# A change to a kernel

A Trainium2 kernel in raw Bass. Each change is traced through the code before it is run; then its result is given, and at the end why.

## The inputs

The reference program's inputs, by name, type and shape:

~~~text
x: float32 [4, 1024, 256]
ctx_1024: float32 [4, 77, 256]
L0_xattn_W: float32 [256, 256]
L0_xattn_b: float32 [256]
L0_ffn_w_router: float32 [256, 8]
L0_ffn_w1: float32 [8, 256, 1024]
L0_ffn_b1: float32 [8, 1024]
L0_ffn_w2: float32 [8, 1024, 256]
L0_ffn_b2: float32 [8, 256]
L1_xattn_Wk: float32 [256, 256]
L1_xattn_Wv: float32 [256, 256]
L1_xattn_bv: float32 [256]
L1_xattn_Wq: float32 [256, 256]
L1_xattn_bq: float32 [256]
L1_xattn_Wo: float32 [256, 256]
L1_xattn_bo: float32 [256]
L1_ffn_w_gate: float32 [1024, 256]
L1_ffn_w_up: float32 [1024, 256]
L1_ffn_w_down: float32 [256, 1024]
~~~

## The kernel

This version passes the check below. Parts that the changes do not touch are left out, as marked.

~~~python
from contextlib import ExitStack
import concourse.bass as bass
from concourse import mybir
ALU = mybir.AluOpType
ACT = mybir.ActivationFunctionType
AX = mybir.AxisListType
F32 = mybir.dt.float32
F16 = mybir.dt.float16
BF16 = mybir.dt.bfloat16
I32 = mybir.dt.int32
U32 = mybir.dt.uint32
P = 128
B, S, D = 4, 1024, 256
M = 77
E, TOP, H = 8, 2, 1024
KD, KH = D // P, H // P
# ... lines 17 to 23 stand in the diff
LN_EPS = 1e-5
Q_EPS = 1e-5
STAGES = 4
MAGIC = 1.5 * 2.0 ** 23
class Order:
    def __init__(self, eng, sem):
        self.eng, self.sem, self.n = eng, sem, 0
    def did(self, instruction):
        self.n += 1
        instruction.then_inc(self.sem, 1)
    def sync(self):
        if self.n:
            self.eng.wait_ge(self.sem, self.n)
    def clear(self):
        self.sync()
        self.eng.sem_clear(self.sem)
        self.n = 0
def build(nc, x, ctx_in, w0, b0, wr, w1, b1, w2, b2, wk, wv, bv, wq, bq, wo, bo, wg, wu, wd, out):
# ... lines 42 to 44 left out
    sent = nc.dram_tensor("sent", (E * REGION, 2 * D), F16, kind="Internal").ap()
    made = nc.dram_tensor("made", (NBLK * BLK, D), F32, kind="Internal").ap()
    tern_kept = nc.dram_tensor("tern_kept", (3, P, H // P * D), BF16, kind="Internal").ap()
    with ExitStack() as keep:
        def sb(name, shape, dt, stack=keep):
            return stack.enter_context(nc.sbuf_tensor(name, shape, dt))
        def sem(name):
            return keep.enter_context(nc.semaphore(name))
        def pair(name):
            return [sem(f"{name}{s}") for s in range(ST)]
        def pair_sb(name, shape, dt, stack):
            return [sb(f"{name}{s}", shape, dt, stack) for s in range(ST)]
        ps = keep.enter_context(nc.psum_tensor("ps", [P, 8, 512], F32))
        ident = sb("ident", [P, P], F32)
        ident16 = sb("ident16", [P, P], F16)
# ... lines 60 to 62 left out
        before = sb("before", [P, P], BF16)
# ... lines 64 to 78 left out
        block_expert = sb("block_expert", [1, NBLK + 1], I32)
        block_row = sb("block_row", [1, NBLK + 1], I32)
        pad_row = sb("pad_row", [1, E], I32)
        bnum = sb("bnum", [1, NBLK + 1], F32)
# ... lines 83 to 87 left out
        w1h = sb("w1h", [P, E * KD, H], F16, s12)
        w1l = sb("w1l", [P, E * KD, H], F16, s12)
        w2h = sb("w2h", [P, E * KH, D], F16, s12)
# ... lines 91 to 95 left out
        w2l = sb("w2l", [P, E * KH, D], F16, s12)
# ... lines 97 to 113 left out
        s1 = ExitStack()
        xa = pair_sb("xa", [P, TJ, D], F32, s1)
        xn = pair_sb("xn", [P, TJ, D], F32, s1)
        xT = pair_sb("xT", [P, KD, TJ * P], F32, s1)
        pr = pair_sb("pr", [P, TJ, M], F32, s1)
        prT = pair_sb("prT", [M, TJ * P], F32, s1)
        rows = pair_sb("rows", [P, TJ, 2 * D], F16, s1)
        stage = [sb(f"stage{n}", [P, 1024], F32, s1) for n in range(STAGES)]
        stat = pair_sb("stat", [P, TJ, 6], F32, s1)
        mv = pair_sb("mv", [P, TJ, 2], F32, s1)
        nt = pair_sb("nt", [P, 5, TJ], F32, s1)
        nmax = pair_sb("nmax", [P, TJ], F32, s1)
        esum = pair_sb("esum", [P, TJ], F32, s1)
        rinv = pair_sb("rinv", [P, TJ], F32, s1)
        pe_ = pair_sb("pe_", [P, TJ, E], F32, s1)
        top = pair_sb("top", [P, TJ, E], F32, s1)
        topi = pair_sb("topi", [P, TJ, E], U32, s1)
        ex2 = pair_sb("ex2", [P, TJ * TOP], F32, s1)
        hot = pair_sb("hot", [P, TJ * TOP, E], F32, s1)
        picks = pair_sb("picks", [P, TJ, E], BF16, s1)
        pri = pair_sb("pri", [P, TJ, E], BF16, s1)
# ... lines 135 to 141 stand in the diff
        st = ExitStack()
        sb("still_sent", [P, 12 * 1024], mybir.dt.uint8, st)
        cnt = sb("cnt", [P, E], F32, st)
        nb = sb("nb", [P, E], F32, st)
        cum = sb("cum", [P, E + 1], F32, st)
        yhot = sb("yhot", [P, TILES * TOP, E], F32, st)
        ybase = sb("ybase", [P, TILES * TOP], F32, st)
        bcmp = sb("bcmp", [1, NBLK + 1, E], F32, st)
        bcnt = sb("bcnt", [1, NBLK + 1, E], F32, st)
        bexp = sb("bexp", [1, NBLK + 1], F32, st)
# ... lines 152 to 163 stand in the diff
        s3 = ExitStack()
        gy = sb("gy", [P, TJ * TOP, D], F32, s3)
        y_idx = sb("y_idx", [P, TJ * TOP], U32, s3)
        y_wt = sb("y_wt", [P, TJ * TOP], F32, s3)
        xe = pair_sb("xe", [P, TJ, D], F32, s3)
        wgT = sb("wgT", [P, KD, H], BF16, s3)
        wuT = sb("wuT", [P, KD, H], BF16, s3)
        wdT = sb("wdT", [P, KH, D], BF16, s3)
# ... lines 172 to 191 left out
        hqT = pair_sb("hqT", [P, KH, P], BF16, s3)
# ... lines 193 to 195 left out
        consts_made, pool_order, vec_order = sem("consts_made"), sem("pool_order"), sem("vec_order")
        ctx_in_sem, weights_in = sem("ctx_loaded"), sem("weights_loaded")
        setup_mm, setup_out, act_order = sem("setup_mm"), sem("setup_out"), sem("act_order")
        stage_full, high_done, low_done = (
            [sem(f"{name}{n}") for n in range(STAGES)] for name in ("stage_full", "high_done", "low_done"))
        x_in, ln1, xT1_mm, xT1, score_mm, score_max, probs = (
            pair(n) for n in ("x_in", "ln1", "xT1_mm", "xT1", "score_mm", "score_max", "probs"))
        probsT_mm, probsT, attn_mm, x1_made, x1_out, ln2 = (
            pair(n) for n in ("probsT_mm", "probsT", "attn_mm", "x1_made", "x1_out", "ln2"))
        xT2_mm, xT2, logit_mm, logit_max, gates, picked, rank_mm, placed, rows_sent = (
            pair(n) for n in ("xT2_mm", "xT2", "logit_mm", "logit_max", "gates", "picked", "rank_mm",
                              "placed", "rows_sent"))
# ... lines 208 to 216 stand in the diff
            sem(n) for n in ("tern_sum", "tern_total", "tern_quant", "tern_T", "tern_out"))
        tern_saved, tern_back = sem("tern_saved"), [sem(f"tern_back{n}") for n in range(3)]
        y_in, pool_order3 = sem("y_in"), sem("pool_order3")
        x1_in, x2_made, ln3_guess, ln3_rstd, ln3, xT3_mm, xT3_made, score3_mm, score3_max, probs3 = (
            pair(n) for n in ("x1_in", "x2_made", "ln3_guess", "ln3_rstd", "ln3", "xT3_mm", "xT3_made",
                              "score3_mm", "score3_max", "probs3"))
        probsT3_mm, probsT3, attn3_mm, x3_made, ln4_guess, ln4_rstd, ln4, xq_made, xqT_mm, xqT_made = (
            pair(n) for n in ("probsT3_mm", "probsT3", "attn3_mm", "x3_made", "ln4_guess", "ln4_rstd", "ln4",
                              "xq_made", "xqT_mm", "xqT_made"))
        gate_mm, up_mm, relu_made, relu2_made, h_made, h_scale, h_round, hq_made, hqT_mm, hqT_made, down_mm = (
            sem(n) for n in ("gate_mm", "up_mm", "relu_made", "relu2_made", "h_made", "h_scale", "h_round", "hq_made",
                             "hqT_mm", "hqT_made", "down_mm"))
        xo_made, out_done = sem("xo_made"), pair("out_done")
        SMALL = 16 * 11
        SENT = 16 * TJ * TOP * B
        def bank_wide(s):
            return ps[:, 4 * s:4 * s + 2, :]
        def bank_c(s):
            return ps[:, 4 * s + 2, :]
        def bank_d(s):
            return ps[:, 4 * s + 3, :]
        def by_tile(ap, width):
            return ap.rearrange("p (j m) -> p j m", j=TJ)[:, :, 0:width]
        gate_ps = ps[:, 0:2, :].rearrange("p a n -> p (a n)")
        up_ps = ps[:, 2:4, :].rearrange("p a n -> p (a n)")
        turned_ps = ps[:, 4, :].bitcast(BF16)
        down_ps = ps[:, 5, 0:D]
        attn_ps = ps[:, 6:8, :]
        def phase1(unit, loop, start=None):
            if start:
                start()
            with loop(0, B - 1) as b:
                unit((b, 0), (b, 1), (b + 1, 0))
# ... lines 250 to 255 stand in the diff
            def nth(u, b=0):
                return (b + u // ST, u % ST) if not isinstance(b, int) or 0 <= b * ST + u < B * ST else None
            def unit_at(u, b=0):
                unit(*nth(u, b), nth(u - 1, b), nth(u + 1, b), nth(u + 2, b), nth(u + 3, b))
            unit_at(0)
            with loop(0, B - 2) as b:
                unit_at(1, b)
                unit_at(2, b)
            for u in range(B * ST - 3, B * ST):
                unit_at(u)
        def tile_no(b, s, j):
            return b * (ST * TJ) + (s * TJ + j)
        def token_rows(rows_ap, b, s):
            return rows_ap[bass.ds(b * S + s * TJ * P, TJ * P), :].rearrange("(j p) d -> p j d", p=P)
        def block_rows(rows_ap, row):
            return rows_ap[bass.ds(row, BLK), :].rearrange("(h p) c -> p h c", p=P)
        def stage_piece(n):
            return n // 4, n % 4 // 2, n % 2
        def weight_at(which, half, e):
            if which == 0:
                return bass.ds(e * KD + half, 1)
            return bass.ds(e * KH + half * (KH // 2), KH // 2)
        def staged(n, which):
            k = 1 if which == 0 else KH // 2
            return stage[n % STAGES][:].rearrange("p (k c) -> p k c", k=k)
        block = keep.enter_context(nc.Block())
        def pads(eng, experts):
            eng.wait_ge(zeros_made, 1)
            eng.wait_ge(pads_placed, 1)
            for e in experts:
                row = eng.value_load(pad_row[0:1, e:e + 1], min_val=0, max_val=E * REGION - BLK)
                eng.dma_start(block_rows(sent, row), zrow[:]).then_inc(pads_sent, 16)
        @block.sync
        def _(sp):
            for s in range(ST):
                sp.sem_inc(x1_out[s], 16)
            for n in range(STAGES):
                sp.sem_inc(low_done[n], 1)
            sp.dma_start(ctx_sb[:], ctx_in.rearrange("b m d -> m b d")).then_inc(ctx_in_sem, 16)
            for dst, src in ((w0_sb, w0), (wk_sb, wk), (wq_sb, wq), (wv_sb, wv), (wo_sb, wo), (wr_sb, wr)):
                sp.dma_start(dst[:], src.rearrange("(k p) d -> p k d", p=P)).then_inc(weights_in, 16)
# ... lines 297 to 310 left out
            def load_piece(b, n):
                e_off, which, half = stage_piece(n)
                sp.wait_ge(low_done[n % STAGES], b * (8 // STAGES) + n // STAGES + 1)
                if which == 0:
                    src = w1_p[bass.ds(b * 4 + e_off * 2 + half, 1)].rearrange("o p n -> p o n")
                else:
                    src = w2_p[bass.ds(b * 4 + e_off * 2 + half, 1)].rearrange("o p k n -> (o p) k n")
                sp.dma_start(staged(n, which), src).then_inc(stage_full[n % STAGES], 16)
# ... lines 319 to 329 left out
            def sp_start():
                for s in range(ST):
# ... lines 332 to 335 left out
            phase1(sp_unit, sp.Fori, sp_start)
            for s in range(ST):
                sp.wait_ge(x1_out[s], 16 * B + 16)
                sp.wait_ge(picked[s], B)
            pads(sp, range(0, E // 2))
            for s in range(ST):
                sp.wait_ge(rows_sent[s], SENT)
            for n in range(STAGES):
                sp.wait_ge(low_done[n], 8 // STAGES * B + 1)
# ... lines 345 to 364 stand in the diff
                sp.wait_ge(xo_made, tile_no(b, s, TJ - 1) + 1)
                sp.dma_start(token_rows(out_rows, b, s), xo[s][:]).then_inc(out_done[s], 16)
            def x1_of(b, s):
                sp.dma_start(xe[s][:], token_rows(x1_rows, b, s)).then_inc(x1_in[s], 16)
            def sp_start():
# ... lines 370 to 377 left out
            phase3(sp_unit, sp.Fori, sp_start)
            outputs(B - 1, ST - 1)
            for s in range(ST):
                sp.wait_ge(out_done[s], 16 * B + 16)
        @block.gpsimd
        def _(pool):
# ... lines 384 to 391 left out
            o.did(g.iota(iota8[:], [[1, E]], base=0, channel_multiplier=0, allow_small_or_imprecise_dtypes=True))
# ... lines 393 to 395 left out
            o.did(g.affine_select(out=before[:], in_=before[:], compare_op=ALU.is_gt, fill=0.0,
                                  base=0, pattern=[[1, P]], channel_multiplier=-1))
            o.sync()
            g.tensor_copy(ident16[:], ident[:])
            g.tensor_copy(identb[:], ident[:]).then_inc(consts_made, 1)
            pool.wait_ge(setup_out, 13)
            g.memset(zrow[:], 0.0).then_inc(zeros_made, 1)
            g.iota(bnum[:], [[1, NBLK + 1]], base=0, channel_multiplier=0, allow_small_or_imprecise_dtypes=True)
            g.iota(prow[:], [[REGION, E]], base=0, channel_multiplier=0, allow_small_or_imprecise_dtypes=True)\
             .then_inc(consts_made, 1)
            turn = [pool.alloc_register(f"turn{s}") for s in range(ST)]
            for s in range(ST):
                pool.reg_mov(turn[s], 2)
            pool.wait_ge(tern_saved, 16 * 3)
            def low_half(b, n):
                e_off, which, half = stage_piece(n)
                at = weight_at(which, half, b * 2 + e_off)
                hi, lo = ((w1h, w1l), (w2h, w2l))[which]
                pool.wait_ge(high_done[n % STAGES], b * (8 // STAGES) + n // STAGES + 1)
                g.tensor_tensor(lo[:, at, :], staged(n, which), hi[:, at, :], ALU.subtract)\
                 .then_inc(low_done[n % STAGES], 1)
            def send(s, ns):
                for n in ns:
                    g.indirect_dma_start(sent, bass.IndirectOffsetOnAxis(x_slot[s][:, n:n + 1], 0),
                                         rows[s][:, n // TOP, :], None).then_inc(rows_sent[s], 16)
            def pool_unit1(routing, attention, first):
# ... lines 422 to 424 left out
                pool.wait_ge(placed[s], b + 2 if isinstance(b, int) else turn[s])
                pool.reg_add(turn[s], turn[s], 1)
                send(s, range(0, TJ * TOP // 2))
                low_half(b, 4 * s + 2)
                low_half(b, 4 * s + 3)
                send(s, range(TJ * TOP // 2, TJ * TOP))
                pool.wait_ge(rows_sent[s], 16 * TJ * TOP * b + 16 * TJ * TOP)
# ... lines 432 to 438 stand in the diff
                pool.reg_add(counts[key], counts[key], step)
            for key, step in [("y_in", 16 * TJ * TOP)] + \
                    [(f"{n}{s}", 16 if n == "x1" else 1) for n in ("x1", "g3", "g4") for s in range(ST)]:
                counts[key] = pool.alloc_register(f"next_{key}")
                pool.reg_mov(counts[key], step)
            def step(instruction):
                o.did(instruction)
                o.sync()
            def newton(b, s, guess, key, done):
                awaited(guess, 1, f"{key}{s}", b, b + 1)
                y, minus_half, t, off = (nt3[s][:, n, :] for n in (1, 2, 3, 4))
                for _ in range(3):
                    step(g.tensor_tensor(t, y, y, ALU.mult))
                    step(g.tensor_tensor(t, t, minus_half, ALU.mult))
                    step(g.tensor_scalar(t, t, 1.5, None, ALU.add))
# ... lines 454 to 456 left out
            def places(b, s):
                at = bass.ds(b * (ST * TJ * TOP) + s * TJ * TOP, TJ * TOP)
                g.tensor_copy(y_wt[:], weight[:, at])
                step(g.tensor_copy(y_idx[:], y_slot[:, at]))
            def gather(ns):
                for n in ns:
                    g.indirect_dma_start(gy[:, n, :], None, made,
                                         bass.IndirectOffsetOnAxis(y_idx[:, n:n + 1], 0)).then_inc(y_in, 16)
            def weighted(b, s):
                awaited(y_in, 16 * TJ * TOP, "y_in", b, b * ST + s + 1)
                weights = y_wt[:].rearrange("p (n o) -> p n o", o=1).broadcast_to([P, TJ * TOP, D])
                step(g.tensor_tensor(gy[:], gy[:], weights, ALU.mult))
            def summed(b, s):
                both = gy[:].rearrange("p (j k) n -> p j k n", k=TOP)
                step(g.tensor_tensor(both[:, :, 0, :], both[:, :, 0, :], both[:, :, 1, :], ALU.add))
                awaited(x1_in[s], 16, f"x1{s}", b, b + 1)
                g.tensor_tensor(xe[s][:], xe[s][:], both[:, :, 0, :], ALU.add).then_inc(x2_made[s], 1)
# ... lines 474 to 484 left out
            def pool_unit(b, s, before_, second, first, prep):
# ... lines 486 to 497 left out
                if first or second:
                    o.clear()
            def pool_start():
                prepared(0, 0)
                o.clear()
                prepared(0, 1)
                newton(0, 1, ln3_guess[1], "g3", ln3_rstd[1])
                o.clear()
                prepared(1, 0)
                o.clear()
            phase3(pool_unit, pool.Fori, pool_start)
        @block.scalar
        def _(act):
            a = nc.scalar
            BM = B * M
            def out_of(n, dst, src):
                act.wait_ge(setup_mm, n)
                a.activation(dst, src, ACT.Copy).then_inc(setup_out, 1)
            def two_pieces(bank):
                return ps[:, bank, :].rearrange("p (k n) -> p k n", k=KD)
            act.wait_ge(weights_in, SMALL)
            out_of(1, ctxT[:], ps[:, 0:2, 0:BM])
            out_of(2, bcols[:], ps[:, 6, 0:NROW])
# ... lines 521 to 524 left out
            out_of(7, kpT[:], ps[:, 0:2, 0:BM])
            act.wait_ge(setup_out, 2)
            act.wait_ge(setup_mm, 8)
            for k in range(KD):
                last = a.activation(eoT[:, k, :], ps[:, 2 + k, 0:BM], ACT.Identity, bias=bcols[:, k:k + 1])
            last.then_inc(setup_out, 1)
            act.wait_ge(setup_mm, 9)
            for k in range(KD):
                last = a.activation(vpT[:, k, :], ps[:, 4 + k, 0:BM], ACT.Identity, bias=bcols[:, 2 * KD + k:2 * KD + k + 1])
# ... lines 534 to 536 left out
            a.activation(g0[:], ps[:, 0:2, 0:BM], ACT.Copy)
            a.activation(c0[:], ps[0:1, 6, 0:BM], ACT.Copy).then_inc(setup_out, 1)
            act.wait_ge(setup_mm, 11)
            a.activation(g1[:], ps[:, 2:4, 0:BM], ACT.Copy, scale=scale)
            a.activation(c1[:], ps[0:1, 7, 0:BM], ACT.Copy, scale=scale).then_inc(setup_out, 1)
            for h in range(2):
                out_of(12 + h, vo[:, 2 * h:2 * h + 2, :], ps[0:M, 4 + h, :].rearrange("p (b n) -> p b n", b=2))
            def high_half(b, n):
                e_off, which, half = stage_piece(n)
                at = weight_at(which, half, b * 2 + e_off)
                act.wait_ge(stage_full[n % STAGES], 16 * (b * (8 // STAGES) + n // STAGES) + 16)
                a.activation((w1h, w2h)[which][:, at, :], staged(n, which), ACT.Copy).then_inc(high_done[n % STAGES], 1)
            def exponentials(probs_out, scores, neg_max, sums, done):
                for j in range(TJ):
                    last = a.activation(probs_out[:, j, :], scores[:, j, :], ACT.Exp,
                                        bias=neg_max[:, j:j + 1], accum_out=sums[:, j:j + 1])
                last.then_inc(done, 1)
            def scaled_rows(dst, src, numbers, done):
                for j in range(TJ):
                    last = a.activation(dst[:, j, :], src[:, j, :], ACT.Identity,
                                        bias=numbers[:, 4, j:j + 1], scale=numbers[:, 1, j:j + 1])
# ... lines 558 to 600 left out
                exps1(0, 0)
                probsT_out(0, 0)
                norm1(0, 1)
            phase1(act_unit1, act.Fori, act_start1)
            pads(act, range(E // 2, E))
            act.wait_ge(y_placed, 1)
# ... lines 607 to 620 stand in the diff
            def xT3_out(b, s):
                act.wait_ge(xT3_mm[s], b + 1)
                a.activation(xT3[s][:], attn_ps, ACT.Copy).then_inc(xT3_made[s], 1)
            def exps3(b, s):
                act.wait_ge(score3_max[s], b + 1)
                exponentials(pr3[s], by_tile(attn_ps[:, 0, :], M), nmax3[s], esum3[s], probs3[s])
# ... lines 627 to 633 left out
            def hqT_out(t, j):
                act.wait_ge(hqT_mm, t + 1)
                a.activation(hqT[j % 2][:], turned_ps.rearrange("p (c n) -> p c n", c=KH), ACT.Copy)\
# ... lines 637 to 642 left out
            def act_unit(b, s, before_, second, first, prep):
                for j in range(TJ):
# ... lines 645 to 665 left out
                    a.activation(hr[j % 2][:], hh[j % 2][:], ACT.Identity, bias=magic[:, 0:1],
# ... lines 667 to 678 left out
                normalised(0, 1, ln3_rstd, ln3)
                xT3_out(0, 1)
            phase3(act_unit, act.Fori, act_start)
            hqT_out(tile_no(B - 1, ST - 1, TJ - 1), TJ - 1)
        @block.vector
        def _(dve):
# ... lines 685 to 691 stand in the diff
                for j in range(TJ):
                    last = v.bn_stats(stat_[:, j, :], src[:, j, :])
                o.did(last)
                o.sync()
                for j in range(TJ):
                    last = v.bn_aggr(mv_[:, j, :], stat_[:, j, :])
                o.did(last)
                o.sync()
                ve, y, minus_half, t, off = (nt_[:, n, :] for n in range(5))
                o.did(v.tensor_scalar(ve, mv_[:, :, 1], LN_EPS, None, ALU.add))
                o.sync()
                v.tensor_scalar(minus_half, ve, -0.5, None, ALU.mult)
                o.did(v.tensor_scalar(t.bitcast(I32), ve.bitcast(I32), 1, None, ALU.logical_shift_right))
                o.sync()
                o.did(v.tensor_scalar(y.bitcast(I32), t.bitcast(I32), -1.0, float(0x5F3759DF), ALU.mult, ALU.add))
                for _ in range(3):
                    o.sync()
                    o.did(v.tensor_tensor(t, y, y, ALU.mult))
                    o.sync()
                    o.did(v.tensor_tensor(t, t, minus_half, ALU.mult))
                    o.sync()
                    o.did(v.scalar_tensor_tensor(y, t, 1.5, y, ALU.add, ALU.mult))
                o.sync()
                v.scalar_tensor_tensor(off, mv_[:, :, 0], -1.0, y, ALU.mult, ALU.mult).then_inc(done, 1)
            def neg_max(dst, src, done):
                v.tensor_reduce(dst[:], src, AX.X, ALU.max, negate=True).then_inc(done, 1)
            def step(instruction):
                o.did(instruction)
                o.sync()
            for n in range(3):
                dve.wait_ge(tern_in[n], 16)
                v.tensor_reduce(tsum[:, n:n + 1], tern[n][:], AX.X, ALU.add, apply_absolute_value=True)\
# ... lines 724 to 732 left out
            def x1(b, s):
                dve.wait_ge(probs[s], b + 1)
                o.did(v.reciprocal(rinv[s][:], esum[s][:]))
# ... lines 736 to 738 left out
                for j in range(TJ):
                    last = v.scalar_tensor_tensor(xa[s][:, j, :], out4[:, j, :], rinv[s][:, j:j + 1],
                                                  xa[s][:, j, :], ALU.mult, ALU.add)
# ... lines 742 to 745 left out
            def sent_rows(b, s):
                dve.wait_ge(rows_free[s], b + 1)
                dve.wait_ge(ln2[s], b + 1)
                o.did(v.tensor_copy(rows[s][:, :, 0:D], xn[s][:]))
                o.sync()
                o.did(v.tensor_tensor(rows[s][:, :, D:2 * D], xn[s][:], rows[s][:, :, 0:D], ALU.subtract))
# ... lines 752 to 754 left out
            def picked_experts(b, s):
                dve.wait_ge(gates[s], b + 1)
                o.did(v.reciprocal(rinv[s][:], esum[s][:]))
                o.sync()
                o.did(v.tensor_tensor(pe_[s][:], pe_[s][:], rinv[s][:].unsqueeze(2).to_broadcast([P, TJ, E]),
# ... lines 760 to 763 left out
                o.did(last)
# ... lines 765 to 767 left out
                o.did(last)
                o.sync()
                at = bass.ds((b * ST + s) * TJ * TOP, TJ * TOP)
                v.tensor_copy(weight[:, at].rearrange("p (j k) -> p j k", k=TOP), top[s][:, :, 0:TOP])
                o.did(v.tensor_copy(ex2[s][:].rearrange("p (j k) -> p j k", k=TOP), topi[s][:, :, 0:TOP]))
                o.sync()
                v.tensor_copy(expert[:, at], ex2[s][:])
                o.did(v.tensor_tensor(hot[s][:], iota8[:].unsqueeze(1).to_broadcast([P, TJ * TOP, E]),
# ... lines 776 to 778 left out
                o.did(v.tensor_tensor(picks[s][:], pairs[:, :, 0, :], pairs[:, :, 1, :], ALU.add))
                for j in range(TJ):
                    o.sync()
                    o.did(v.tensor_tensor(prior[:, j + 1, :], prior[:, j, :], picks[s][:, j, :], ALU.add))
                o.sync()
                o.did(v.tensor_copy(pri[s][:], prior[:, 0:TJ, :]))
                o.sync()
                v.tensor_copy(prior[:, 0, :], prior[:, TJ, :]).then_inc(picked[s], 1)
            def places(b, s):
                dve.wait_ge(rank_mm[s], b + 1)
                ranks = bank_c(s)[:, 64:64 + TJ * E].rearrange("p (j e) -> p j e", j=TJ)
                o.did(v.tensor_tensor(prod[s][:].rearrange("p (j k) e -> p j k e", k=TOP),
# ... lines 791 to 793 left out
                o.did(v.tensor_reduce(rk2[s][:], prod[s][:], AX.X, ALU.add))
                o.sync()
                at = bass.ds((b * ST + s) * TJ * TOP, TJ * TOP)
                o.did(v.tensor_copy(rank[:, at], rk2[s][:]))
                v.scalar_tensor_tensor(x_slot[s][:], ex2[s][:], float(REGION), rk2[s][:], ALU.mult, ALU.add)\
                 .then_inc(placed[s], 1)
            def dve_unit1(routing, attention, first):
# ... lines 801 to 811 left out
                o.clear()
            def ternary_weights():
                dve.wait_ge(tern_total, 1)
                step(v.tensor_scalar(wmean[:], ps[:, 7, 0:3], 1.0 / (D * H), Q_EPS, ALU.mult, ALU.max))
                step(v.reciprocal(tscale[:], wmean[:]))
                for n in range(3):
                    w = tern[n][:]
                    step(v.tensor_scalar(w, w, tscale[:, n:n + 1], MAGIC, ALU.mult, ALU.add))
                    step(v.tensor_scalar(w, w, MAGIC - 1.0, MAGIC + 1.0, ALU.max, ALU.min))
                    v.tensor_scalar(ternq[n], w, MAGIC, None, ALU.subtract).then_inc(tern_quant, 1)
                    dve.wait_ge(tern_quant, n + 1)
            def dve_start1():
                first_norm(0, 0)
                first_norm(0, 1)
                ternary_weights()
                max1(0, 0)
                x1(0, 0)
# ... lines 829 to 835 stand in the diff
            v.tensor_tensor(pad_row[:], prow[:], cnt[0:1, :], ALU.add).then_inc(pads_placed, 1)
            step(v.tensor_scalar(nb[:], cnt[:], 1.0 / BLK, 0.5 - 0.5 / BLK, ALU.mult, ALU.add))
            step(v.tensor_scalar(nb[:], nb[:], MAGIC, None, ALU.add))
            step(v.tensor_scalar(nb[:], nb[:], MAGIC, None, ALU.subtract))
            step(v.memset(cum[:], 0.0))
            for e in range(E):
                step(v.tensor_tensor(cum[:, e + 1:e + 2], cum[:, e:e + 1], nb[:, e:e + 1], ALU.add))
            step(v.tensor_scalar(bexp[:, 0:1], cum[0:1, E:E + 1], 1.0, None, ALU.subtract))
            step(v.tensor_scalar(bnum[:], bnum[:], bexp[:, 0:1], None, ALU.min))
            NB1 = NBLK + 1
            step(v.tensor_tensor(bcmp[:], cum[0:1, 1:E + 1].unsqueeze(1).to_broadcast([1, NB1, E]),
                                 bnum[:].unsqueeze(2).to_broadcast([1, NB1, E]), ALU.is_le))
            v.tensor_reduce(bexp[:], bcmp[:], AX.X, ALU.add)
            step(v.tensor_tensor(bcnt[:], bcmp[:], nb[0:1, :].unsqueeze(1).to_broadcast([1, NB1, E]), ALU.mult))
            step(v.tensor_reduce(bcum[:], bcnt[:], AX.X, ALU.add))
            v.tensor_copy(block_expert[:], bexp[:])
            step(v.tensor_tensor(bnum[:], bnum[:], bcum[:], ALU.subtract))
            step(v.tensor_scalar(bnum[:], bnum[:], float(BLK), None, ALU.mult))
            v.scalar_tensor_tensor(block_row[:], bexp[:], float(REGION), bnum[:], ALU.mult, ALU.add)\
             .then_inc(tables, 1)
            NP_ = TILES * TOP
            step(v.tensor_tensor(yhot[:], iota8[:].unsqueeze(1).to_broadcast([P, NP_, E]),
                                 expert[:].unsqueeze(2).to_broadcast([P, NP_, E]), ALU.is_equal))
            step(v.tensor_tensor(yhot[:], yhot[:], cum[:, 0:E].unsqueeze(1).to_broadcast([P, NP_, E]), ALU.mult))
# ... lines 860 to 888 stand in the diff
                    src = ps[:, 5 + k, :].bitcast(BF16)
                    if n < 2:
                        last = v.tensor_copy((wgT, wuT)[n][:, k, :], src)
                    else:
                        last = v.tensor_copy(wdT[:, :, k * P:(k + 1) * P], src.rearrange("p (c n) -> p c n", c=KH))
                last.then_inc(tern_out, 1)
            o.clear()
            def first_sum():
                dve.wait_ge(y_in, 16 * TJ * TOP)
                dve.wait_ge(x1_in[0], 16)
                for k in range(TOP):
                    for j in range(TJ):
                        n = j * TOP + k
                        last = v.scalar_tensor_tensor(xe[0][:, j, :], gy[:, n, :], y_wt[:, n:n + 1],
                                                      xe[0][:, j, :], ALU.mult, ALU.add)
# ... lines 904 to 906 left out
            def stats(src, s, done):
# ... lines 908 to 914 left out
                step(v.tensor_scalar(ve, mv3[s][:, :, 1], LN_EPS, None, ALU.add))
                v.tensor_scalar(minus_half, ve, -0.5, None, ALU.mult)
                step(v.tensor_scalar(t.bitcast(I32), ve.bitcast(I32), 1, None, ALU.logical_shift_right))
                v.tensor_scalar(y.bitcast(I32), t.bitcast(I32), -1.0, float(0x5F3759DF), ALU.mult, ALU.add)\
# ... lines 919 to 925 left out
            def x3(b, s):
                dve.wait_ge(probs3[s], b + 1)
                o.did(v.reciprocal(rinv3[s][:], esum3[s][:]))
# ... lines 929 to 931 left out
                for j in range(TJ):
                    last = v.scalar_tensor_tensor(xc[s][:, j, :], out4[:, j, :], rinv3[s][:, j:j + 1],
                                                  xe[s][:, j, :], ALU.mult, ALU.add)
# ... lines 935 to 938 left out
            def row_scales(b, s):
# ... lines 940 to 944 left out
                for j in range(TJ):
                    last = v.tensor_scalar(xn3[s][:, j, :], xn3[s][:, j, :], xscale[s][:, j:j + 1], MAGIC,
                                           ALU.mult, ALU.add)
                o.did(last)
            def row_integers(b, s):
                o.sync()
                v.tensor_scalar(xq[s][:], xn3[s][:], MAGIC, None, ALU.subtract).then_inc(xq_made[s], 1)
                o.did(v.tensor_scalar(hfac[s][:, 0, :], xmax[s][:], 1.0 / 127.0, wmean[:, 0:1], ALU.mult, ALU.mult))
# ... lines 953 to 955 left out
            def x4(b, s, j):
                dve.wait_ge(down_mm, tile_no(b, s, j) + 1)
                v.scalar_tensor_tensor(xo[s][:, j, :], down_ps, hm[s][:, 4, j:j + 1], xc[s][:, j, :],
                                       ALU.mult, ALU.add).then_inc(xo_made, 1)
            def dve_unit(b, s, before_, second, first, prep):
                for j in range(TJ):
# ... lines 962 to 975 left out
                    o.did(v.tensor_scalar(back, lim, 1.0 / 127.0, wmean[:, 2:3], ALU.mult, ALU.mult))
# ... lines 977 to 982 left out
                    v.tensor_scalar(hq[j % 2][:], hr[j % 2][:], MAGIC, None, ALU.subtract).then_inc(hq_made, 1)
# ... lines 984 to 993 left out
                o.clear()
            def dve_start():
# ... lines 996 to 1003 left out
                dve.sem_inc(ln3_guess[0], 1)
                dve.sem_inc(ln4_guess[0], 1)
                row_scales(0, 0)
                row_integers(0, 0)
                o.clear()
            phase3(dve_unit, dve.Fori, dve_start)
            x4(B - 1, ST - 1, TJ - 1)
        @block.tensor
        def _(pe):
# ... lines 1013 to 1019 stand in the diff
                return nc.tensor.matmul(out_, in_, identity, start=True, stop=True, is_transpose=True)
            pe.wait_ge(consts_made, 1)
            pe.wait_ge(ctx_in_sem, 16)
            for k in range(KD):
                for b in range(B):
                    last = tr(ps[:, k, b * M:(b + 1) * M], ctx_sb[:, b, k * P:(k + 1) * P], ident[0:M, 0:M])
            last.then_inc(setup_mm, 1)
            pe.wait_ge(weights_in, SMALL)
            tr(ps[:, 6, 0:NROW], bcols_in[:], ident[0:NROW, 0:NROW]).then_inc(setup_mm, 1)
            for n, w in enumerate((w0_sb, wk_sb, wv_sb, wo_sb)):
                for k in range(KD):
                    for c in range(KD):
                        last = tr(ps[:, 2 + n, k * D + c * P:k * D + (c + 1) * P], w[:, c, k * P:(k + 1) * P], ident[:])
                last.then_inc(setup_mm, 1)
            def product(bank, w, rhs):
                for m in range(KD):
                    for k in range(KD):
                        last = mm(ps[:, bank + m, 0:BM], w[:, k, m * P:(m + 1) * P], rhs[:, k, :], k == 0, k == KD - 1)
# ... lines 1038 to 1043 left out
            for k in range(KD):
                mm(ps[0:1, 6, 0:BM], bcols[:, k:k + 1], eoT[:, k, :], k == 0, k == KD - 1)
            product(0, w0_sb, eoT).then_inc(setup_mm, 1)
            for k in range(KD):
                mm(ps[0:1, 7, 0:BM], bcols[:, KD + k:KD + k + 1], kpT[:, k, :], k == 0, k == KD - 1)
            product(2, wq_sb, kpT).then_inc(setup_mm, 1)
            pe.wait_ge(setup_out, 9)
            for b in range(B):
                dst = ps[0:M, 4 + b // 2, b % 2 * D:b % 2 * D + D]
                for k in range(KD):
                    mm(dst, vpT[:, k, b * M:(b + 1) * M], woT[:, k, :], k == 0, False)
                last = mm(dst, ones[0:1, 0:M], bo_row[:], False, True)
# ... lines 1056 to 1059 left out
            mm(ps[:, 7, 0:3], ones[:], tsum[:], True, True).then_inc(tern_total, 1)
            pe.wait_ge(setup_out, 13)
            def transposed_tiles(s, src, identity, dst):
                for j in range(TJ):
                    for k in range(KD):
                        last = tr(dst[:, k, j * P:(j + 1) * P], src[:, j, k * P:(k + 1) * P], identity)
                return last
            def scores(bank, b, xT_, g_, c_):
                at = bass.ds(b * M, M)
                for j in range(TJ):
                    dst = bank[:, j * P:j * P + M]
                    for k in range(KD):
                        mm(dst, xT_[:, k, j * P:(j + 1) * P], g_[:, k, at], k == 0, False)
                    last = mm(dst, ones[0:1, :], c_[:, at], False, True)
                return last
            def transposed_probs(bank, pr_):
                for j in range(TJ):
                    last = tr(bank[0:M, j * P:(j + 1) * P], pr_[:, j, :], ident[:])
                return last
            def attend(banks, b, prT_, values):
                rhs = values[:, bass.ds(b, 1), :].rearrange("m o d -> m (o d)")
                for j in range(TJ):
                    last = mm(banks[:, j // 2, j % 2 * D:j % 2 * D + D], prT_[:, j * P:(j + 1) * P], rhs, True, True)
# ... lines 1083 to 1099 left out
            def logits(b, s):
                pe.wait_ge(xT2[s], b + 1)
                for j in range(TJ):
                    for k in range(KD):
                        last = mm(bank_c(s)[:, j * E:(j + 1) * E], xT[s][:, k, j * P:(j + 1) * P], wr_sb[:, k, :],
                                  k == 0, k == KD - 1)
                last.then_inc(logit_mm[s], 1)
            def ranks(b, s):
                pe.wait_ge(picked[s], b + 1)
                dst = bank_c(s)[:, 64:64 + TJ * E]
                mm(dst, before[:], picks[s][:].rearrange("p j e -> p (j e)"), True, False)
                mm(dst, onesb[:], pri[s][:].rearrange("p j e -> p (j e)"), False, True).then_inc(rank_mm[s], 1)
# ... lines 1112 to 1125 left out
                turn_probs1(0, 0)
                attend1(0, 0)
            phase1(pe_unit1, pe.Fori, pe_start1)
            for s in range(ST):
                pe.wait_ge(placed[s], B + 1)
            mm(ps[:, 0, 0:E], onesb[:], prior[:, 0, :], True, True).then_inc(count_mm, 1)
# ... lines 1132 to 1176 stand in the diff
                    pe.wait_ge(tern_out, n)
                for k in range(KD):
                    for c in range(KH):
                        at = c * D + k * P if n < 2 else k * H + c * P
                        last = tr(ps[:, 5 + k, :].bitcast(BF16)[:, c * P:(c + 1) * P], ternb[n][:, at:at + P], identb[:])
# ... lines 1182 to 1199 left out
            def turn_hidden(t, j):
                pe.wait_ge(hq_made, t + 1)
                for c in range(KH):
                    last = tr(turned_ps[:, c * P:(c + 1) * P], hq[j % 2][:, c * P:(c + 1) * P], identb[:])
                last.then_inc(hqT_mm, 1)
            def down(t, j):
                pe.wait_ge(hqT_made, t + 1)
                if not isinstance(t, int) or t:
                    pe.wait_ge(xo_made, t)
                for c in range(KH):
                    last = mm(down_ps, hqT[j % 2][:, c, :], wdT[:, c, :], c == 0, c == KH - 1)
                last.then_inc(down_mm, 1)
            def widened(dst, w, s, j):
                for half in range(2):
                    n = slice(half * 512, half * 512 + 512)
                    for k in range(KD):
                        last = mm(dst[:, n], xqT[s][:, k, j * P:(j + 1) * P], w[:, k, n], k == 0, k == KD - 1)
# ... lines 1217 to 1270 left out
            phase3(pe_unit, pe.Fori, pe_start)
            turn_hidden(tile_no(B - 1, ST - 1, TJ - 1), TJ - 1)
            down(tile_no(B - 1, ST - 1, TJ - 1), TJ - 1)
# ... lines 1274 to 1289 left out
~~~

## The check

Each version is built for the chip and then run in the instruction-level simulator with its race detector on. The run must end, and the outputs must be finite and agree with the reference within bounds. A version can fail by a data race, a semaphore race, a deadlock, NaN or inf, wrong values, a read of memory that it has not written, or a refusal by the build. The simulator fills memory that was never written with NaN and refuses most reads of bytes that still belong to an earlier tile.

## Change 1, to the kernel above

~~~diff
--- before.py
+++ after.py
@@ -17,7 +17,7 @@
 TOK = B * S
 ST, TJ = 2, 4
 TILES = TOK // P
-BLK = 256
+BLK = 128
 NBLK = TOK * TOP // BLK + E - 1
 REGION = TOK + BLK
 NROW = 3 * KD + E * KH
@@ -135,7 +135,7 @@
         prod = pair_sb("prod", [P, TJ * TOP, E], F32, s1)
         rk2 = pair_sb("rk2", [P, TJ * TOP], F32, s1)
         x_slot = pair_sb("x_slot", [P, TJ * TOP], U32, s1)
-        zrow = sb("zrow", [P, 2, 2 * D], F16, s1)
+        zrow = sb("zrow", [P, BLK // P, 2 * D], F16, s1)
         s1.close()
         ternb = [sb(f"ternb{n}", [P, H // P * D], BF16, s12)[:] for n in range(3)]
         sb("still_used", [P, 16 * 1024], mybir.dt.uint8, s12)
@@ -152,12 +152,11 @@
         bcum = sb("bcum", [1, NBLK + 1], F32, st)
         st.close()
         s2 = ExitStack()
-        bx = sb("bx", [P, 2, 2 * D], F16, s2)
-        bxT = sb("bxT", [P, 2 * KD, BLK], F16, s2)
-        hid = sb("hid", [P, KH, BLK], F32, s2)
-        hidh = sb("hidh", [P, KH, BLK], F16, s2)
-        hidl = sb("hidl", [P, KH, BLK], F16, s2)
-        by = sb("by", [P, 2, D], F32, s2)
+        bxT = pair_sb("bxT", [P, 2 * KD, BLK], F16, s2)
+        hid = pair_sb("hid", [P, KH, BLK], F32, s2)
+        hidh = pair_sb("hidh", [P, KH, BLK], F16, s2)
+        hidl = pair_sb("hidl", [P, KH, BLK], F16, s2)
+        by = pair_sb("by", [P, D], F32, s2)
         b2_sb = sb("b2_sb", [P, E, D], F32, s2)
         s2.close()
         s12.close()
@@ -208,9 +207,9 @@
         rows_free, ln1_rstd, ln2_rstd = pair("rows_free"), pair("ln1_rstd"), pair("ln2_rstd")
         zeros_made, count_mm, tables, pads_sent = sem("zeros_made"), sem("count_mm"), sem("tables"), sem("pads_sent")
         y_placed = sem("y_placed")
-        bx_in, bxT_mm, bxT_made = sem("bx_in"), sem("bxT_mm"), sem("bxT_made")
+        bx_in = pair("bx_in")
         hid_mm, hid_made, hid_split = sem("hid_mm"), sem("hid_made"), sem("hid_split")
-        b2_in, by_mm, by_made, by_out = sem("b2_in"), sem("by_mm"), sem("by_made"), sem("by_out")
+        b2_in, by_mm, by_made, by_out = sem("b2_in"), sem("by_mm"), sem("by_made"), pair("by_out")
         tern_in = [sem(f"tern_in{n}") for n in range(3)]
         pads_placed = sem("pads_placed")
         tern_sum, tern_total, tern_quant, tern_T, tern_out = (
@@ -250,6 +249,11 @@
                 unit((b, 1), (b + 1, 0), (b + 1, 1))
             unit((B - 1, 0), (B - 1, 1), None)
             unit((B - 1, 1), None, None)
+        def phase2(block, loop):
+            with loop(0, NBLK // ST) as m:
+                for s in range(ST):
+                    block(m * ST + s, m, s, True)
+            block(NBLK - 1, NBLK // ST, 0, False)
         def phase3(unit, loop, start=None):
             if start:
                 start()
@@ -345,20 +349,25 @@
             sp.wait_ge(pads_sent, 16 * E)
             sp.wait_ge(y_placed, 1)
             sp.wait_ge(tern_saved, 16 * 3)
-            def load_block(n):
+            def load_block(n, s):
                 row = sp.value_load(block_row[0:1, bass.ds(n, 1)], min_val=0, max_val=E * REGION - BLK)
-                sp.dma_start(bx[:], block_rows(sent, row)).then_inc(bx_in, 16)
-            load_block(0)
+                sp.dma_start_transpose(out=bxT[s][:], in_=sent[bass.ds(row, BLK), :]).then_inc(bx_in[s], 16)
+            for s in range(ST):
+                load_block(s, s)
             sp.dma_start(b2_sb[:].rearrange("p e n -> p (e n)"),
                          b2.rearrange("(a e) n -> a (e n)", a=1).to_broadcast([P, E * D])).then_inc(b2_in, 16)
             for n in range(3):
                 sp.dma_start(ternb[n], tern_kept[n]).then_inc(tern_back[n], 16)
-            with sp.Fori(0, NBLK) as n:
-                sp.wait_ge(bxT_mm, n + 1)
-                load_block(n + 1)
-                sp.wait_ge(by_made, 2 * n + 3)
-                sp.dma_start(block_rows(made, n * BLK), by[:]).then_inc(by_out, 16)
-            sp.wait_ge(by_out, 16 * NBLK + 16)
+            def sp_block(n, m, s, more):
+                if more:
+                    sp.wait_ge(hid_mm, KH * n + KH)
+                    load_block(n + ST, s)
+                sp.wait_ge(by_made, n + 3)
+                sp.dma_start(made[bass.ds(n * BLK, BLK), :], by[s][:]).then_inc(by_out[s], 16)
+            phase2(sp_block, sp.Fori)
+            sp.wait_ge(bx_in[1], 16 * (NBLK // ST) + 16)
+            for s in range(ST):
+                sp.wait_ge(by_out[s], 16 * (NBLK // ST) + 16)
             for s in range(ST):
                 sp.dma_start(xe[s][:], token_rows(x1_rows, 0, s)).then_inc(x1_in[s], 16)
             def outputs(b, s):
@@ -432,7 +441,8 @@
                 pool.sem_inc(rows_free[s], 1)
             phase1(pool_unit1, pool.Fori)
             o = Order(pool, pool_order3)
-            pool.wait_ge(by_out, 16 * NBLK + 16)
+            for s in range(ST):
+                pool.wait_ge(by_out[s], 16 * (NBLK // ST) + 16)
             counts = {}
             def awaited(signal, step, key, b, nth):
                 pool.wait_ge(signal, step * nth if isinstance(b, int) else counts[key])
@@ -607,14 +617,14 @@
             act.wait_ge(tables, 1)
             for s in range(ST):
                 act.wait_ge(rows_sent[s], SENT)
-            with act.Fori(0, NBLK) as n:
+            def act_block(n, m, s, more):
                 e = act.value_load(block_expert[0:1, bass.ds(n, 1)], min_val=0, max_val=E - 1)
                 for c in range(KH):
                     act.wait_ge(hid_mm, KH * n + c + 1)
                     bias = bcols[:, bass.ds(e * KH + (3 * KD + c), 1)]
-                    act.wait_ge(tables, 1)
-                    a.activation(hid[:, c, :], ps[:, c % 4, 0:BLK], ACT.Gelu_apprx_tanh, bias=bias)\
+                    a.activation(hid[s][:, c, :], ps[:, c % 4, 0:BLK], ACT.Gelu_apprx_tanh, bias=bias)\
                      .then_inc(hid_made, 1)
+            phase2(act_block, act.Fori)
             def normalised(b, s, rstd, done):
                 act.wait_ge(rstd[s], b + 1)
                 scaled_rows(xn3[s], (xe if rstd is ln3_rstd else xc)[s], nt3[s], done[s])
@@ -685,7 +695,9 @@
             for s in range(ST):
                 dve.sem_inc(rows_free[s], 1)
                 dve.sem_inc(out_done[s], 16)
-            dve.sem_inc(by_out, 16)
+                dve.sem_inc(by_out[s], 16)
+            dve.sem_inc(by_mm, 1)
+            dve.sem_inc(by_made, 2)
             v = nc.vector
             o = Order(dve, vec_order)
             def row_factors(src, stat_, mv_, nt_, done):
@@ -829,7 +841,7 @@
                 o.clear()
             phase1(dve_unit1, dve.Fori, dve_start1)
             dve.wait_ge(consts_made, 2)
-            for n in range(2):
+            for n in range(STAGES):
                 dve.wait_ge(low_done[n], 8 // STAGES * B + 1)
             dve.wait_ge(count_mm, 1)
             step(v.tensor_copy(cnt[:], ps[:, 0, 0:E]))
@@ -860,29 +872,29 @@
             step(v.tensor_reduce(ybase[:], yhot[:], AX.X, ALU.add))
             v.scalar_tensor_tensor(y_slot[:], ybase[:], float(BLK), rank[:], ALU.mult, ALU.add).then_inc(y_placed, 1)
             dve.wait_ge(y_placed, 1)
-            def transposed_block(n):
-                dve.wait_ge(bxT_mm, n + 1)
-                v.tensor_copy(bxT[:], ps[:, 6, :].bitcast(F16).rearrange("p (c n) -> p c n", c=2 * KD))\
-                 .then_inc(bxT_made, 1)
-            transposed_block(0)
             dve.wait_ge(b2_in, 16)
             o.clear()
-            with dve.Fori(0, NBLK) as n:
+            def split_hidden(n, s):
+                for c in range(0, KH, 4):
+                    dve.wait_ge(hid_made, KH * n + c + 4)
+                    if not isinstance(n, int) or n:
+                        dve.wait_ge(by_mm, n)
+                    o.did(v.tensor_copy(hidh[s][:, c:c + 4, :], hid[s][:, c:c + 4, :]))
+                    o.sync()
+                    v.tensor_tensor(hidl[s][:, c:c + 4, :], hid[s][:, c:c + 4, :], hidh[s][:, c:c + 4, :],
+                                    ALU.subtract).then_inc(hid_split, 1)
+            def dve_block(n, m, s, more):
                 e = dve.value_load(block_expert[0:1, bass.ds(n, 1)], min_val=0, max_val=E - 1)
-                for c in range(0, KH, 2):
-                    dve.wait_ge(hid_made, KH * n + c + 2)
-                    o.did(v.tensor_copy(hidh[:, c:c + 2, :], hid[:, c:c + 2, :]))
-                    o.sync()
-                    v.tensor_tensor(hidl[:, c:c + 2, :], hid[:, c:c + 2, :], hidh[:, c:c + 2, :], ALU.subtract)\
-                     .then_inc(hid_split, 1)
-                transposed_block(n + 1)
-                dve.wait_ge(by_out, 16 * n + 16)
-                for h in range(2):
-                    dve.wait_ge(by_mm, 2 * n + h + 1)
-                    v.tensor_tensor(by[:, h, :], ps[:, 4 + h, 0:D],
-                                    b2_sb[:, bass.ds(e, 1), :].rearrange("p a n -> p (a n)"), ALU.add)\
-                     .then_inc(by_made, 1)
+                if more:
+                    split_hidden(n + 1, 1 - s)
+                dve.wait_ge(by_out[s], 16 * m + 16)
+                dve.wait_ge(by_mm, n + 2)
+                v.tensor_tensor(by[s][:], ps[:, 4 + s, 0:D], b2_sb[:, bass.ds(e, 1), :].rearrange("p a n -> p (a n)"),
+                                ALU.add).then_inc(by_made, 1)
                 o.clear()
+            split_hidden(0, 0)
+            o.clear()
+            phase2(dve_block, dve.Fori)
             for n in range(3):
                 dve.wait_ge(tern_T, n + 1)
                 for k in range(KD):
@@ -1013,7 +1025,6 @@
             BM = B * M
             for s in range(ST):
                 pe.sem_inc(placed[s], 1)
-            pe.sem_inc(by_made, 1)
             def mm(out_, lhsT, rhs, first, last):
                 return nc.tensor.matmul(out_, lhsT, rhs, start=first, stop=last)
             def tr(out_, in_, identity):
@@ -1132,45 +1143,39 @@
             pe.wait_ge(tables, 1)
             for n in range(STAGES):
                 pe.wait_ge(low_done[n], 8 // STAGES * B + 1)
-            def transpose_block(n):
-                pe.wait_ge(bx_in, 16 * n + 16)
-                bank = ps[:, 6, :].bitcast(F16).rearrange("p (c n) -> p c n", c=2 * KD)
-                for h in range(2):
-                    for c in range(2 * KD):
-                        last = tr(bank[:, c, h * P:(h + 1) * P], bx[:, h, c * P:(c + 1) * P], ident16[:])
-                last.then_inc(bxT_mm, 1)
-            transpose_block(0)
-            with pe.Fori(0, NBLK) as n:
+            def widen_block(n, loads, s):
                 e = pe.value_load(block_expert[0:1, bass.ds(n, 1)], min_val=0, max_val=E - 1)
-                pe.wait_ge(bxT_made, n + 1)
+                pe.wait_ge(bx_in[s], loads * 16 + 16)
                 for c in range(KH):
-                    if c >= 4:
+                    if not isinstance(n, int) or n or c >= 4:
                         pe.wait_ge(hid_made, KH * n + c - 3)
                     dst = ps[:, c % 4, 0:BLK]
                     cols = slice(c * P, (c + 1) * P)
                     for k in range(KD):
                         hi = w1h[:, bass.ds(e * KD + k, 1), cols].rearrange("p a n -> p (a n)")
                         lo = w1l[:, bass.ds(e * KD + k, 1), cols].rearrange("p a n -> p (a n)")
-                        mm(dst, hi, bxT[:, k, :], k == 0, False)
-                        mm(dst, hi, bxT[:, KD + k, :], False, False)
-                        last = mm(dst, lo, bxT[:, k, :], False, k == KD - 1)
+                        mm(dst, hi, bxT[s][:, k, :], k == 0, False)
+                        mm(dst, hi, bxT[s][:, KD + k, :], False, False)
+                        last = mm(dst, lo, bxT[s][:, k, :], False, k == KD - 1)
                     last.then_inc(hid_mm, 1)
-                transpose_block(n + 1)
-                pe.wait_ge(by_made, 2 * n + 1)
-                for h in range(2):
-                    dst = ps[:, 4 + h, 0:D]
-                    rows_ = slice(h * P, (h + 1) * P)
-                    for c in range(KH):
-                        if h == 0 and c % 2 == 0:
-                            pe.wait_ge(hid_split, KH // 2 * n + c // 2 + 1)
-                        hi = w2h[:, bass.ds(e * KH + c, 1), :].rearrange("p a n -> p (a n)")
-                        lo = w2l[:, bass.ds(e * KH + c, 1), :].rearrange("p a n -> p (a n)")
-                        mm(dst, hidh[:, c, rows_], hi, c == 0, False)
-                        mm(dst, hidh[:, c, rows_], lo, False, False)
-                        last = mm(dst, hidl[:, c, rows_], hi, False, c == KH - 1)
-                    last.then_inc(by_mm, 1)
-            pe.wait_ge(by_made, 2 * NBLK + 1)
-            pe.wait_ge(bxT_made, NBLK + 1)
+            def pe_block(n, m, s, more):
+                if more:
+                    widen_block(n + 1, m + s, 1 - s)
+                e = pe.value_load(block_expert[0:1, bass.ds(n, 1)], min_val=0, max_val=E - 1)
+                dst = ps[:, 4 + s, 0:D]
+                pe.wait_ge(by_made, n + 1)
+                for c in range(KH):
+                    if c % 4 == 0:
+                        pe.wait_ge(hid_split, 2 * n + c // 4 + 1)
+                    hi = w2h[:, bass.ds(e * KH + c, 1), :].rearrange("p a n -> p (a n)")
+                    lo = w2l[:, bass.ds(e * KH + c, 1), :].rearrange("p a n -> p (a n)")
+                    mm(dst, hidh[s][:, c, :], hi, c == 0, False)
+                    mm(dst, hidh[s][:, c, :], lo, False, False)
+                    last = mm(dst, hidl[s][:, c, :], hi, False, c == KH - 1)
+                last.then_inc(by_mm, 1)
+            widen_block(0, 0, 0)
+            phase2(pe_block, pe.Fori)
+            pe.wait_ge(by_made, NBLK + 2)
             for n in range(3):
                 pe.wait_ge(tern_back[n], 16)
                 if n:
~~~

### Trace

1. Hunks in order.
   - BLK becomes 128, so NBLK = 8192/128 + 7 = 71 and REGION = 4224. `zrow` becomes [P,1,512].
   - s2 loses `bx`. `bxT`, `hid`, `hidh`, `hidl` and `by` become pairs.
   - `bx_in` and `by_out` become pairs; `bxT_mm` and `bxT_made` go.
   - `phase2` is added: loop over m, then one tail block.
   - SP: `load_block` becomes a DMA transpose into `bxT[s]`, and stores go to `made` with new end waits.
   - Pool: end waits on `by_out[s]`.
   - ACT: `hid[s]`, with the inner `tables` wait removed.
   - DVE: seeds on `by_out[s]`, `by_mm` and `by_made`; `low_done` wait over all four stages; `split_hidden` runs one block ahead.
   - PE: its `by_made` seed is gone; `widen_block` runs one block ahead on banks 0-3, output on banks 4 and 5; bank 6 transposes are gone.

2. Sizes and tables. Ceiling: cnt/128 + 0.5 - 1/256, rounded by MAGIC. Remainder 0 gives k+0.496, so k; remainder 1 gives k+0.504, so k+1; remainder 127 gives k+1.488, so k+1. The tables hold 72 entries. The largest `n` loaded is 69+2 = 71, which is inside. A pad starts at most at e*4224+4096 and ends at the region's end. `made` has 71*128 rows, and block 70 ends exactly there.

3. Overlay of s2 on s1 (bytes per partition, before padding).
   - s1: xa, xn and xT to 24576, pr to 27040, prT to 31136, rows to 39328, stage0 to 43424, stage1 to 47520, stage2 to 51616, stage3 to 55712, small tiles after.
   - st and s2 start after ternb (12288) plus `still_used` (16384), at 28672.
   - st: cnt at 40960, yhot to about 43108, bcmp to 45668, bcnt to 47972, bcum to about 48548. It now reaches stage2. `for n in range(STAGES): dve.wait_ge(low_done[n], ...)` covers that.
   - s2: bxT to 30720, hid to 38912, hidh to 43008, hidl to 47104, by to 49152, b2_sb to 57344. `hid` lies over `rows`; ACT has `act.wait_ge(rows_sent[s], SENT)`. `b2_sb` lies over stage2 and stage3; SP waited on every `low_done` and on `y_placed`.
   The overlay closes. s1 shrinks by 1024 while the three printed tables grow by 384 together. The s3 total cannot be formed from the printed lines.

4. Is the transpose legal? The source is 128 x 512 of 2 bytes in DRAM, the destination is SBUF, and the issuer is SP. The Trainium skill's DMA page asks for HWDGE, a 2-byte dtype, an SBUF destination and partitions in multiples of 16; all hold. It also warns of two transposing streams. Only SP transposes among the printed lines, so there is one stream. The layout needed is bxT[p, c, n] = sent[n, c*128+p]; whether the builder takes the 3-D output is not shown, so a small doubt stays.

5. `bx_in`. Block 0: PE waits `bx_in[0]` >= 16. In `pe_block(0,0,0)`, `widen_block(1, 0, 1)` waits `bx_in[1]` >= 16. In `pe_block(1,0,1)`, `widen_block(2, 1, 0)` waits `bx_in[0]` >= 32. SP refills `bxT[s]` with n+2 only after `hid_mm` >= 8n+8, so the old buffer has been read, and the earlier load on that semaphore had been awaited by PE. Loads on slot 1: blocks 1, 3, ..., 71, which is 36, total 576 = 16*35+16. The end wait on `bx_in[1]` is exact.

6. Banks 0-3. Chunk c of block n needs chunk 8n+c-4 read, which is `hid_made` >= 8n+c-3, as written. At n=1, c=0 this gives 5, correct. Can ACT overwrite `hid[s]` before block n-2 is split? `hid_mm` of block n comes from PE's `pe_block(n-1)`, after `pe_block(n-2)` waited `hid_split` >= 2(n-2)+2. Ordered.

7. `hidh[s]` and `hidl[s]`. `split_hidden(n)` waits `by_mm` >= n. With the seed of 1, that means n-1 blocks done, hence block n-2, the slot's former user. At n=2 it needs 2, so block 0 is done. Right.

8. `by_mm` and `by_made`. DVE reads its bank at `by_mm` >= n+2 = seed 1 plus n+1 blocks. PE waits `by_made` >= n+1 = seed 2 plus n-1 blocks, so bank 4+s was read for block n-2. SP waits n+3 = seed 2 plus n+1 blocks. PE's last wait is 73 = 71+2. Both seeds are DVE's, at its start, before anything that depends on them. No deadlock: at n=0 PE widens block 1, ACT serves it, DVE splits block 1 with `by_mm` >= 1 already met by the seed, then waits 2, which PE reaches after `hid_split` 2.

9. `by_out` during the loop. DVE seeds each with 16. Block n = 2m+s waits `by_out[s]` >= 16m+16, which is the seed plus m stores. At m=0 it is 16; at m=17 it is 288; at the tail m=35, s=0 it is 576. The tail wait therefore covers blocks 0, 2, ..., 68, the 35 earlier stores of slot 0, and that is right for reusing `by[0]`.

10. `by_out` at the end. Is `16 * (NBLK // ST) + 16` = 576 enough for both slots? Slot 1 stores blocks 1, 3, ..., 69, 35 stores, so 16+560 = 576: exact. Slot 0 also stores block 70, through `block(NBLK - 1, NBLK // ST, 0, False)`, so 36 stores: 16+576 = 592. The end wait of 576 is already met once block 68 has landed. It is the very value DVE waited for before it even wrote `by[0]` for block 70. Nothing in this wait covers the store of block 70.

11. Does another line order that store? SP issues it, then waits `bx_in[1]` and `by_out[s]` at 576, then issues the `xe` loads. The Trainium skill's DMA page states that two DMAs through one queue are not ordered in completion; only the full semaphore count shows that data landed. Pool waits only on `by_out[0]` and `by_out[1]` at 576, then gathers with `g.indirect_dma_start(gy[:, n, :], None, made, ...)`, whose source is the whole of `made`. Lines between are partly left out, but the printed store count proves that Pool's `by_out` wait does not see block 70. Pool can pass it before DVE or SP reaches block 70. So `made[8960:9088]` is written by a DMA while the gather reads `made`. The read of `by[0]` by that store also stays open while s3 tiles take over the SBUF beneath.

12. Weighing. The counters of steps 5 to 9 close, and so does the overlay of step 3. The fault is the missed 36th store on slot 0: the odd NBLK gives slot 0 one block more, and both end waits on it fall 16 short. It is a write and a read of DRAM without order on every schedule, though the values might still come out right. The detector should report it. The remaining doubt is a build refusal of the transpose form. Forecast: a data race on `made`, or on `by[0]`, at the passage from phase 2 to phase 3.

Verdict before the run: it fails with a data race (chance of passing: 4 in 100).

### Result

The version passed the check. It also gave the right result on a Trainium2 chip.

## Why change 1 passed

A near version read memory that it had not written, or went out of bounds:

~~~text
RuntimeError: Attempt to read data for sbuf tensor stage2 (id: 72) accessed memory that's potentially conflicting with
  - bcnt (line 50, 
~~~

From that version to this one:

~~~diff
--- before.py
+++ after.py
@@ -363,5 +363,5 @@
                     sp.wait_ge(hid_mm, KH * n + KH)
                     load_block(n + ST, s)
-                sp.wait_ge(by_made, n + 1)
+                sp.wait_ge(by_made, n + 3)
                 sp.dma_start(made[bass.ds(n * BLK, BLK), :], by[s][:]).then_inc(by_out[s], 16)
             phase2(sp_block, sp.Fori)
@@ -697,4 +697,6 @@
                 dve.sem_inc(out_done[s], 16)
                 dve.sem_inc(by_out[s], 16)
+            dve.sem_inc(by_mm, 1)
+            dve.sem_inc(by_made, 2)
             v = nc.vector
             o = Order(dve, vec_order)
@@ -840,5 +842,5 @@
             phase1(dve_unit1, dve.Fori, dve_start1)
             dve.wait_ge(consts_made, 2)
-            for n in range(2):
+            for n in range(STAGES):
                 dve.wait_ge(low_done[n], 8 // STAGES * B + 1)
             dve.wait_ge(count_mm, 1)
@@ -876,6 +878,6 @@
                 for c in range(0, KH, 4):
                     dve.wait_ge(hid_made, KH * n + c + 4)
-                    if not isinstance(n, int) or n > 1:
-                        dve.wait_ge(by_mm, n - 1)
+                    if not isinstance(n, int) or n:
+                        dve.wait_ge(by_mm, n)
                     o.did(v.tensor_copy(hidh[s][:, c:c + 4, :], hid[s][:, c:c + 4, :]))
                     o.sync()
@@ -887,5 +889,5 @@
                     split_hidden(n + 1, 1 - s)
                 dve.wait_ge(by_out[s], 16 * m + 16)
-                dve.wait_ge(by_mm, n + 1)
+                dve.wait_ge(by_mm, n + 2)
                 v.tensor_tensor(by[s][:], ps[:, 4 + s, 0:D], b2_sb[:, bass.ds(e, 1), :].rearrange("p a n -> p (a n)"),
                                 ALU.add).then_inc(by_made, 1)
@@ -1162,6 +1164,5 @@
                 e = pe.value_load(block_expert[0:1, bass.ds(n, 1)], min_val=0, max_val=E - 1)
                 dst = ps[:, 4 + s, 0:D]
-                if not isinstance(n, int):
-                    pe.wait_ge(by_made, n - 1)
+                pe.wait_ge(by_made, n + 1)
                 for c in range(KH):
                     if c % 4 == 0:
@@ -1175,5 +1176,5 @@
             widen_block(0, 0, 0)
             phase2(pe_block, pe.Fori)
-            pe.wait_ge(by_made, NBLK)
+            pe.wait_ge(by_made, NBLK + 2)
             for n in range(3):
                 pe.wait_ge(tern_back[n], 16)
~~~

The riskiest place is where `st` lies over the `stage` tiles, and step 3's sums recount correctly. With `NBLK` at 71, `bcmp` and `bcnt` take 72·8·4 = 2304 bytes each. Counted from the base of s1, `bcnt` occupies 45668 to 47972, and `stage2` begins at 47520. At `BLK = 256` the tables had 40 entries and the `st` tables ended near 46244, so waiting for `low_done` 0 and 1 was enough.

The larger table needs a wait that covers `stage2` too, and `for n in range(STAGES):` before `dve.wait_ge(low_done[n], 8 // STAGES * B + 1)` gives it. The near version kept `range(2)`, and its message names a read of `stage2` against `bcnt`. The reader is likely Pool's subtract or ACT's copy.

The short `by_out[0]` wait is real: 576 against a final 592. It likely did no harm because the gather reads only the rows that `y_slot` names. With `bnum` clamped by `ALU.min` to the last real block, block 70 merely repeats that block, and no `y_slot` points at its rows unless the counts fill all 71 blocks. That detector coverage follows gathered rows is inferred; a line left out may also order the store. The full-71 case was not run.

The trace in hindsight. Steps 11 and 12 went wrong. Step 11 says the gather's "source is the whole of `made`" and step 12 calls it unordered "on every schedule". The counts in step 10 are right: 36 stores on slot 0, one not awaited.

What was assumed is that the gather touches the last block. The gather reads only rows named by `y_idx`, built from `cum` and `rank`. Using block 70 needs padding of 71·128 − 8192 = 896 rows, out of at most 8·127 = 1016. The printed clamp and `y_slot` show this.

Step 11 also claims s3 tiles take over `by[0]`. s3 starts after `s12.close()`, at the base of weights totalling 131072 bytes, so `by` lies at least 131072 + 47104 bytes further on. The printed s3 tiles reach nowhere near that; the rest are not shown. Unless a line left out orders it, the unawaited store remains in this version as a latent input-dependent hazard, since the Trainium skill's DMA page says that only the full semaphore count means that all the data has landed.

To carry over. When a block size shrinks and tables sized by the block count grow, recompute their end against the tiles they overlay and extend the waits to each tile newly reached. Before calling an unawaited indirect read a certain race, check which rows its indices can name.
